# A change to a kernel

A Trainium2 kernel in raw Bass. Each change is traced through the code before it is run; then its result is given, and at the end why.

## The inputs

The reference program's inputs, by name, type and shape:

~~~text
x: float32 [32, 64, 256]
ctx_2048: float32 [32, 64, 256]
g_xattn: float32 [1]
g_ffn: float32 [1]
L0_xattn_gamma: float32 []
L0_ffn_router_weight: float32 [16, 256]
L0_ffn_router_bias: float32 [16]
L0_ffn_gate_up_proj: float32 [16, 256, 512]
L0_ffn_gate_up_proj_bias: float32 [16, 512]
L0_ffn_down_proj: float32 [16, 256, 256]
L0_ffn_down_proj_bias: float32 [16, 256]
~~~

## The kernel

This version passes the check below. Parts that the changes do not touch are left out, as marked.

~~~python
from contextlib import ExitStack
import concourse.bass as bass
from concourse import mybir
F32 = mybir.dt.float32
BF16 = mybir.dt.bfloat16
U32 = mybir.dt.uint32
I32 = mybir.dt.int32
ALU = mybir.AluOpType
ACT = mybir.ActivationFunctionType
AX = mybir.AxisListType
IndexOnAxis = bass.IndirectOffsetOnAxis
P = 128
EPS = 1e-5
ALPHA = 1.702
LIMIT = 7.0
HEADS = 8
TOPK = 4
MROW = 96
MB_PARTS = 3
def flamingo_gated_kernel(nc, x, ctx_in, g_xattn, g_ffn, gamma, router_w, router_b,
                          gate_up, gate_up_b, down, down_b, out):
    NB, CH, L = x.shape
    DH = CH // HEADS
    E, H, F2 = gate_up.shape
    D = F2 // 2
    TOK = NB * CH
    NT = TOK // P
    PAIRS = 2 * HEADS
    HC = H // P
    SCALE = float(DH) ** -0.5
    NPROD = 6
    STK = NPROD * DH
    REGION = P + TOK
    ROWS = E * REGION + P
    YSLOTS = 12
    PW = H + E
    MT = TOK * TOPK // P + E
    MWORDS = MT // 4 + 1
    SKIP = 2 * TOK * TOPK
    assert (P, L, MT % 4) == (2 * CH, H, 0)
    x_rows = x.rearrange("b c l -> (b c) l")
    ctx_rows = ctx_in.rearrange("b c l -> (b c) l")
    out_rows = out.rearrange("b c l -> (b c) l")
    stacks = nc.dram_tensor("stacks", [NT, 2 * NPROD, P, L], BF16, kind="Internal").ap()
    att_raw = nc.dram_tensor("att_raw", [NB * 2, P, L], F32, kind="Internal").ap()
    rden_dram = nc.dram_tensor("rden_dram", [NB * HEADS, L], F32, kind="Internal").ap()
    xd = nc.dram_tensor("xd", [ROWS, PW], F32, kind="Internal").ap()
    yd = nc.dram_tensor("yd", [TOPK * TOK, H], F32, kind="Internal").ap()
    with ExitStack() as stack:
        def sb(name, shape, dt):
            return stack.enter_context(nc.sbuf_tensor(name, shape, dt))
        def sem(name):
            return stack.enter_context(nc.semaphore(name))
        bank = [stack.enter_context(nc.psum_tensor(f"bank{i}", [P, 512], F32)) for i in range(8)]
        S1, ST = bank[0:2], bank[2:4]
        PV, MVB, HB, RB = bank[4:8]
        GU, XTB, ATB, YB = bank[0:2], bank[2], bank[3], bank[4:6]
        wgu = sb("wgu", [P, E, HC, F2], F32)
        wdn = sb("wdn", [P, E, HC, H], F32)
        xs = sb("xs", [P, NT, L], F32)
# ... lines 61 to 63 left out
        stk = area[:, 4096:12288].bitcast(BF16).rearrange("p (s two j l) -> p s two j l", s=4, two=2, j=HEADS)
# ... lines 65 to 68 left out
        vt = work[:, 4096:5120].rearrange("p (s c j v) -> p s c j v", s=2, c=2, j=PAIRS)
# ... lines 70 to 105 left out
        zpay = sb("zpay", [P, PW], F32)
        wr = sb("wr", [P, HC, E], F32)
# ... lines 108 to 118 left out
        seen = sb("seen", [P, 2, E], BF16)
# ... lines 120 to 123 left out
        gates = sb("gates", [P, 3], F32)
        minus_half = sb("minus_half", [P, 1], F32)
        ident = sb("ident", [P, P], F32)
        identb = sb("identb", [P, P], BF16)
        before = sb("before", [P, P], BF16)
        ones = sb("ones", [P, P], BF16)
        iota_i = work[:, 0:3 * TOPK * E].bitcast(I32).rearrange("p (n k e) -> p n k e", n=3, k=TOPK)
        iota_f = sb("iota_f", [P, 3, TOPK, E], F32)
        e_iota, k_base, e_region = iota_f[:, 0], iota_f[:, 1], iota_f[:, 2, 0]
        tok_i = sb("tok_i", [P, NT], I32)
        tok_f = sb("tok_f", [P, NT], F32)
# ... lines 135 to 137 left out
        cnt, tiles_of, ends, begins, base, started, done, held = (sb(n, [P, E], F32) for n in
            ("cnt", "tiles_of", "ends", "begins", "base", "started", "done", "held"))
# ... lines 140 to 145 left out
        tab_word = sb("tab_word", [1, MWORDS], I32)
        idxc = sb("idxc", [P, 4], U32)
        names = """passed x_in small_in w_in bias_in consts gates_ready wr_T wr_ready
            stats1 var1 var2 rstd1 q_ready k1_ready q1_ready kr_ready rem_ready k2_ready q2_ready split_ready stats1_link
            scores scores_T max_ready exp_ready pv_ready mpart_ready mpart_link m_T m_T_copied
            v_T v_T_copied o_copied rden_ready x1_ready x1_link stats2 stats2_link rstd2 h_ready h_T
            h_T_copied logits route_link route1 ranks route2 scattered counts table_link tile_rows_ready tile_rows_T table_ready stacks_set zpay_set late_link late_consts
            x_T x_T_copied gu_ready act_T act_T_copied y_ready y_copied biased gate_ready sig_ready act_link
            act_ready dest_ready wts_link wts_ready exp_w fin_ready rd_out zero_in x_in_late setup_link sum_link pow_link""".split()
        S = {n: sem(n) for n in names}
        parts_out = [sem(f"parts_out{i}") for i in range(2)]
        stk_in = [sem(f"stk_in{i}") for i in range(4)]
        mrow_in = [sem(f"mrow_in{i}") for i in range(4)]
        cs_in = [sem(f"cs_in{i}") for i in range(2)]
        cv_in = [sem(f"cv_in{i}") for i in range(2)]
# ... lines 161 to 165 left out
        y_out = [sem(f"y_out{i}") for i in range(4)]
        yk_in = [sem(f"yk_in{i}") for i in range(YSLOTS)]
        fin_out = sem("fin_out")
        class Step:
            def __init__(self, half, odd):
                self.half, self.odd, self.loop = half, odd, not isinstance(half, int)
            def on(self, lag):
                return self.loop or 0 <= 2 * self.half + self.odd - lag < NT
            def tile(self, lag):
                a, odd = divmod(self.odd - lag, 2)
                return 2 * self.half + 2 * a + odd, self.half + a, odd
            def least(self, v, small):
                return self.loop or v >= small
        LAST = NT + 5
        def steps(eng, body):
            for t in range(-2, 6):
                body(Step(t // 2, t % 2))
            with eng.Fori(3, 7) as half:
                body(Step(half, 0))
                body(Step(half, 1))
            for t in range(14, LAST):
                body(Step(t // 2, t % 2))
        def wait(eng, step, s, v):
            if step.least(v, 1):
                eng.wait_ge(s, v)
        def settle(eng):
            eng.sem_inc(S["passed"], 1)
        def chain(eng, s, per, u):
            count = [0]
            def link(ins):
                count[0] += 1
                assert count[0] <= per
                ins.then_inc(s, 1)
                eng.wait_ge(s, u * per + count[0])
            return link
        def chunk_loop(eng, body):
            for i in range(-1, 4):
                body(i // 4, i % 4)
            with eng.Fori(1, MT // 4 - 1) as quarter:
                for r in range(4):
                    body(quarter, r)
            for i in range(MT - 4, MT + 2):
                body(i // 4, i % 4)
        def etile(quarter, r, lag):
            a, slot = divmod(r - lag, 4)
            i = 4 * quarter + 4 * a + slot
            return i, quarter + a, slot, (not isinstance(i, int)) or 0 <= i < MT
        def tile_rows(rows, u):
            return rows[bass.ds(P * u, P)].rearrange("(a d) l -> d a l", d=DH)
        def experts_of(eng, quarter):
            held_word = eng.value_load(tab_word[0:1, bass.ds(quarter, 1)], min_val=0, max_val=2 ** 24 - 1)
            return lambda k: (held_word >> (4 * (k + 2))) & (E - 1)
        block = stack.enter_context(nc.Block())
        @block.sync
        def _(sp):
            for t in range(2):
                sp.dma_start(xs[:, t], tile_rows(x_rows, t)).then_inc(S["x_in"], 16)
            sp.dma_start(cs[:, 0], tile_rows(ctx_rows, 0)).then_inc(cs_in[0], 16)
            sp.dma_start(gates[:, 0:1], g_xattn.rearrange("(a b) -> a b", a=1).to_broadcast([P, 1])).then_inc(S["small_in"], 16)
            sp.dma_start(gates[:, 1:2], g_ffn.rearrange("(a b) -> a b", a=1).to_broadcast([P, 1])).then_inc(S["small_in"], 16)
            sp.dma_start(gates[:, 2:3], gamma.to_broadcast([P, 1])).then_inc(S["small_in"], 16)
            sp.dma_start(br[:], router_b.rearrange("(a e) -> a e", a=1).to_broadcast([P, E])).then_inc(S["small_in"], 16)
            sp.dma_start(wr_nat[:], router_w).then_inc(S["small_in"], 16)
            def stack_read(s, u, uh, r, b):
                sp.wait_ge(parts_out[r], 48 * (uh + 1))
                settle(sp)
                wait(sp, s, S["scores_T"], PAIRS * (u - 2) + HEADS * (b + 1))
                settle(sp)
                src = stacks[bass.ds(u, 1)].rearrange("o (two i) (d a) l -> (o i d) two a l", two=2, a=PAIRS)
                slot = 2 * r + b
                sp.dma_start(stk[0:STK, slot], src[:, :, HEADS * b:HEADS * (b + 1)]).then_inc(stk_in[slot], 16)
            def bias_load(to, rows, four):
                some = slice(4 * four, 4 * four + 4)
                sp.dma_start(to[:, some], rows[some].unsqueeze(0).to_broadcast([P, 4, rows.shape[1]])).then_inc(S["bias_in"], 16)
            def slot_bias(slot):
                sp.wait_ge(S["scores_T"], HEADS * (2 * NT - 3 + slot))
                bias_load(bias_gu, gate_up_b, slot)
            def body(s):
                t = None if s.loop else 2 * s.half + s.odd
                if s.on(3):
                    u, uh, r = s.tile(3)
                    sp.wait_ge(S["rden_ready"], u + 1)
                    settle(sp)
                    to = rden_dram[bass.ds(16 * u, 16)].rearrange("a (s i) -> (a s) i", s=8)
                    sp.dma_start(to, rden[:, r]).then_inc(S["rd_out"], 16)
                if s.on(0):
                    stack_read(s, *s.tile(0), 1)
                if s.on(-2) and (s.loop or t > -2):
                    u, uh, r = s.tile(-2)
                    wait(sp, s, S["rem_ready"], u - 1)
                    settle(sp)
                    sp.dma_start(cs[:, r], tile_rows(ctx_rows, u)).then_inc(cs_in[r], 16)
                if t == NT:
                    slot_bias(1)
                if s.on(-1):
                    u, uh, r = s.tile(-1)
# ... lines 262 to 272 left out
                if s.on(3):
                    u, uh, r = s.tile(3)
                    sp.wait_ge(S["rd_out"], 16 * (u + 1))
                    settle(sp)
                    wait(sp, s, S["x1_ready"], u)
# ... lines 278 to 280 left out
                if s.on(2):
                    u, uh, r = s.tile(2)
# ... lines 283 to 285 left out
                    wait(sp, s, S["rden_ready"], u - 1)
                    settle(sp)
                    sp.dma_start(den[:, r], src[DH].rearrange("a (s i) -> a s i", s=8)).then_inc(nat_in[r], 16)
                    wait(sp, s, S["x1_ready"], u - 1)
                    settle(sp)
                    sp.dma_start(nat[:, r], src[0:DH]).then_inc(nat_in[r], 16)
                if s.on(-1):
                    if t == -1:
                        sp.wait_ge(S["stacks_set"], 2)
                    stack_read(s, *s.tile(-1), 0)
                if t == NT:
                    bias_load(bias_dn, down_b, 0)
                if t == NT + 1:
                    slot_bias(3)
                if s.on(0):
                    expert = s.tile(0)[0]
                    if s.on(0) and (s.loop or expert > 0):
                        sp.wait_ge(S["m_T_copied"], 2 * expert + 1)
                        settle(sp)
                    sp.dma_start(wgu[:, expert], gate_up[expert].rearrange("(c p) f -> p c f", p=P)).then_inc(S["w_in"], 16)
                if s.on(0):
                    sp.dma_start(wdn[:, expert], down[expert].rearrange("(c p) f -> p c f", p=P)).then_inc(S["w_in"], 16)
                if t in range(4):
                    sp.wait_ge(S["zpay_set"], 1)
                    to = xd[4 * t * REGION:4 * (t + 1) * REGION].rearrange("(e r) f -> r e f", e=4)
                    sp.dma_start(to[0:P], zpay[:].unsqueeze(1).to_broadcast([P, 4, PW])).then_inc(S["zero_in"], 16)
                if t == 4:
                    sp.dma_start(xd[E * REGION:ROWS], zpay[:]).then_inc(S["zero_in"], 16)
                if t == NT - 2:
                    bias_load(bias_dn, down_b, 1)
                if t == NT - 1:
                    bias_load(bias_dn, down_b, 3)
                    slot_bias(0)
                if t == NT:
                    slot_bias(2)
            for t in range(2, NT):
                sp.dma_start(xs[:, t], tile_rows(x_rows, t)).then_inc(S["x_in_late"], 16)
            steps(sp, body)
            sp.wait_ge(S["tile_rows_ready"], 1)
            sp.wait_ge(S["zero_in"], 16 * (E // 4 + 1))
            for r in range(2):
                sp.wait_ge(sc_out[r], 16 * TOPK * NT // 2)
            def expert_loads(quarter, r):
                i, iq, slot, on = etile(quarter, r, -1)
                if on:
                    if not isinstance(iq, int) or iq >= 1:
                        sp.wait_ge(S["x_T"], i - 3)
                        sp.wait_ge(S["dest_ready"], i - 3)
                    row = sp.value_load(tab_row[0:1, bass.ds(i, 1)], min_val=0, max_val=ROWS - P)
                    sp.dma_start(xt[:, slot], xd[bass.ds(row, P)]).then_inc(xt_in[slot], 16)
            chunk_loop(sp, expert_loads)
            for r in range(4):
                sp.wait_ge(y_out[r], 16 * (MT // 4))
            yv = yd.rearrange("(k t p) f -> t p k f", k=TOPK, p=P)
            for u in range(YSLOTS):
                sp.dma_start(yk[:, u], yv[u]).then_inc(yk_in[u], 16)
            for u in range(NT):
                sp.wait_ge(S["fin_ready"], u + 1)
                if u + YSLOTS < NT:
                    sp.dma_start(yk[:, u], yv[u + YSLOTS]).then_inc(yk_in[u], 16)
                sp.dma_start(tile_rows(out_rows, u), xs[:, u]).then_inc(fin_out, 16)
            sp.wait_ge(fin_out, 16 * NT)
        @block.gpsimd
        def _(pool):
            link = chain(pool, S["setup_link"], 12, 0)
            link(nc.gpsimd.memset(zpay[:, 0:H], 0.0))
            nc.gpsimd.memset(zpay[:, H:PW].bitcast(U32), SKIP).then_inc(S["zpay_set"], 1)
            link(nc.gpsimd.memset(ident[:], 0.0))
            link(nc.gpsimd.affine_select(out=ident[:], in_=ident[:], compare_op=ALU.not_equal, fill=1.0, base=0,
                                         pattern=[[-1, P]], channel_multiplier=1))
            link(nc.gpsimd.tensor_copy(identb[:], ident[:]))
            link(nc.gpsimd.memset(ones[:], 1.0))
            link(nc.gpsimd.affine_select(out=before[:], in_=ones[:], compare_op=ALU.is_gt, fill=0.0, base=0,
                                         pattern=[[1, P]], channel_multiplier=-1))
            nc.gpsimd.memset(minus_half[:], -0.5)
            nc.gpsimd.memset(vt[:, :, :, :, DH:2 * DH], 1.0)
            nc.gpsimd.memset(seen[:], 0.0)
            nc.gpsimd.iota(iota_i[:, 0], pattern=[[0, TOPK], [1, E]], base=0, channel_multiplier=0)
            nc.gpsimd.iota(iota_i[:, 1], pattern=[[TOK, TOPK], [0, E]], base=0, channel_multiplier=0)
            nc.gpsimd.iota(iota_i[:, 2], pattern=[[0, TOPK], [REGION, E]], base=P, channel_multiplier=0)
            link(nc.gpsimd.iota(tok_i[:], pattern=[[P, NT]], base=0, channel_multiplier=1))
            nc.gpsimd.tensor_copy(iota_f[:], iota_i[:])
            link(nc.gpsimd.tensor_copy(tok_f[:], tok_i[:]))
            nc.gpsimd.tensor_copy(tok_f[:], tok_f[:]).then_inc(S["consts"], 1)
            def late_consts():
                nc.gpsimd.memset(stk[:, :, 0].bitcast(F32), 0.0).then_inc(S["stacks_set"], 1)
                nc.gpsimd.memset(etab[:], 0.0)
                nc.gpsimd.memset(upto[:], 1.0)
                nc.gpsimd.tensor_scalar(minus_row[:], tok_f[:, 0:1], float(-P), float(-P), ALU.mult, ALU.add)
                nc.gpsimd.tensor_copy(tile_no[:], tok_f[:, 0:1]).then_inc(S["late_link"], 1)
                pool.wait_ge(S["late_link"], 1)
                nc.gpsimd.affine_select(out=upto[:], in_=upto[:], compare_op=ALU.is_ge, fill=0.0, base=0,
                                        pattern=[[1, E], [-1, E]], channel_multiplier=0).then_inc(S["late_consts"], 1)
            def rstd(rs, u, r, got, done):
                pool.wait_ge(got, u + 1)
                settle(pool)
                nc.gpsimd.tensor_tensor(rs[:, r, 1:2], rs[:, r, 0:1], minus_half[:], ALU.pow).then_inc(done, 1)
            def max_parts(s, b):
                n = 2 * s.tile(0)[0] + b
                b = b % 2
                pool.wait_ge(S["max_ready"], HEADS * (n + 1))
                link = chain(pool, S["mpart_link"], 3, n)
                wait(pool, s, S["m_T"], n - 1)
                settle(pool)
                link(nc.gpsimd.tensor_copy(mpart[:, b, 0], mx[:, b]))
                link(nc.gpsimd.tensor_tensor(mrem[:, b], mx[:, b], mpart[:, b, 0], ALU.subtract))
                settle(pool)
                link(nc.gpsimd.tensor_copy(mpart[:, b, 1], mrem[:, b]))
                nc.gpsimd.tensor_tensor(mpart[:, b, 2], mrem[:, b], mpart[:, b, 1], ALU.subtract).then_inc(S["mpart_ready"], 1)
            def scatter_rows(s, choices):
                u, uh, r = s.tile(5)
                pool.wait_ge(S["route2"], u + 1)
                settle(pool)
                for k in choices:
                    nc.gpsimd.indirect_dma_start(out=xd, out_offset=IndexOnAxis(slots[:, r, k:k + 1], 0),
                                                 in_=pay[:, r], in_offset=None).then_inc(sc_out[r], 16)
            def body(s):
                if not s.loop and 2 * s.half + s.odd == -1:
                    late_consts()
                if s.on(1):
                    max_parts(s, -1)
                if s.on(4):
                    u, uh, r = s.tile(4)
                    rstd(rs2, u, r, S["var2"], S["rstd2"])
                if s.on(5):
                    scatter_rows(s, (0,))
                if s.on(-2):
                    u, uh, r = s.tile(-2)
                    pool.wait_ge(S["k1_ready"], u + 1)
                    nc.gpsimd.tensor_tensor(kr[:], cs[:, r], parts[:, r, K1], ALU.subtract).then_inc(S["kr_ready"], 1)
                    rstd(rs1, u, r, S["var1"], S["rstd1"])
                if s.on(0):
                    max_parts(s, 0)
                if s.on(3):
                    u, uh, r = s.tile(3)
                    pool.wait_ge(nat_in[r], 32 * (uh + 1))
                    pool.wait_ge(rdb_in, 16 * (u + 1))
                    link = chain(pool, S["x1_link"], 1, u)
                    link(nc.gpsimd.tensor_tensor(nat[:, r], nat[:, r], rdb[:], ALU.mult))
                    nc.gpsimd.tensor_tensor(xs[:, u], xs[:, u], nat[:, r], ALU.add).then_inc(S["x1_ready"], 1)
                if s.on(-2):
                    u, uh, r = s.tile(-2)
                    pool.wait_ge(S["q1_ready"], u + 1)
                    nc.gpsimd.tensor_tensor(qf[:], qf[:], parts[:, r, Q1], ALU.subtract).then_inc(S["rem_ready"], 1)
                if s.on(5):
                    scatter_rows(s, (1,))
                if s.on(-2):
                    u, uh, r = s.tile(-2)
                    pool.wait_ge(S["k2_ready"], u + 1)
                    nc.gpsimd.tensor_tensor(parts[:, r, K3], kr[:], parts[:, r, K2], ALU.subtract)
                    pool.wait_ge(S["q2_ready"], u + 1)
                    nc.gpsimd.tensor_tensor(parts[:, r, Q3], qf[:], parts[:, r, Q2], ALU.subtract).then_inc(S["split_ready"], 1)
                if s.on(5):
                    scatter_rows(s, (2, 3))
            steps(pool, body)
            def scatter(quarter, r):
                i, iq, slot, on = etile(quarter, r, 2)
                if on:
                    pool.wait_ge(S["y_copied"], i + 1)
                    settle(pool)
                    nc.gpsimd.indirect_dma_start(out=yd, out_offset=IndexOnAxis(idxc[:, slot:slot + 1], 0),
                                                 in_=ysb[:, slot], in_offset=None, bounds_check=TOPK * TOK - 1,
                                                 oob_is_err=False).then_inc(y_out[slot], 16)
            chunk_loop(pool, scatter)
        @block.scalar
        def _(act_e):
            act_e.wait_ge(S["small_in"], 80)
            nc.scalar.activation(gates[:, 0:2], gates[:, 0:2], ACT.Tanh).then_inc(S["gates_ready"], 1)
            act_e.wait_ge(S["wr_T"], 1)
            nc.scalar.copy(wr[:], HB[:, 0:HC * E].rearrange("p (c e) -> p c e", c=HC)).then_inc(S["wr_ready"], 1)
            def body(s):
                for b in range(2):
                    for j in range(HEADS):
                        if s.on(1):
                            u = s.tile(1)[0]
                            n = PAIRS * u + HEADS * b + j
                            act_e.wait_ge(S["scores_T"], n + 1)
                            wait(act_e, s, S["pv_ready"], 2 * (2 * u + b - 1) + j // 4 + 1)
                            nc.scalar.activation(prob[:, j], ST[j % 2][:], ACT.Exp, scale=SCALE).then_inc(S["exp_ready"], 1)
                        at = HEADS * b + j
                        if s.on(-2):
                            u, uh, r = s.tile(-2)
                            if at == 5:
                                act_e.wait_ge(cs_in[r], 16 * (uh + 1))
                                wait(act_e, s, parts_out[r], 48 * uh)
                                wait(act_e, s, S["split_ready"], u)
                                nc.scalar.copy(parts[:, r, K1], cs[:, r]).then_inc(S["k1_ready"], 1)
                            if at == 10:
                                act_e.wait_ge(S["q_ready"], u + 1)
                                nc.scalar.copy(parts[:, r, Q1], qf[:]).then_inc(S["q1_ready"], 1)
                            if at == 9:
                                act_e.wait_ge(S["kr_ready"], u + 1)
                                nc.scalar.copy(parts[:, r, K2], kr[:]).then_inc(S["k2_ready"], 1)
                            if at == 13:
                                act_e.wait_ge(S["rem_ready"], u + 1)
                                nc.scalar.copy(parts[:, r, Q2], qf[:]).then_inc(S["q2_ready"], 1)
                        if at == 8 and s.on(0):
                            t, th, r = s.tile(0)
                            act_e.wait_ge(S["v_T"], t + 1)
                            wait(act_e, s, S["pv_ready"], 4 * (t - 1))
                            nc.scalar.copy(vt[:, r, :, :, 0:DH],
                                           HB[:, 0:2 * P].rearrange("p (c j v) -> p c j v", c=2, j=PAIRS)).then_inc(S["v_T_copied"], 1)
                        if j == 3 and (s.on(0) if b else s.on(1)):
                            n = 2 * s.tile(0)[0] + b - 1
                            rm = (b - 1) % 2
                            slot = (2 * s.odd + b - 1) % 4
                            act_e.wait_ge(S["m_T"], n + 1)
                            wait(act_e, s, mrow_in[(slot - 2) % 4], 16 * ((s.half if 2 * s.odd + b - 1 >= 0 else s.half - 1) + (1 if slot >= 2 else 0)))
                            nc.scalar.copy(mT[:, rm], MVB[0:MB_PARTS * PAIRS, 0:P // 2].bitcast(BF16)).then_inc(S["m_T_copied"], 1)
                        if j == 3 and (s.on(1) if b else s.on(2)):
                            n = 2 * s.tile(0)[0] + b - 3
                            act_e.wait_ge(S["pv_ready"], 2 * (n + 1))
                            wait(act_e, s, o_out, 16 * n)
                            nc.scalar.copy(osb[:], PV[:]).then_inc(S["o_copied"], 1)
                        if j == 4:
                            if s.on(0) if b else s.on(1):
                                n = 2 * s.tile(0)[0] + b - 1
                                slot = (2 * s.odd + b - 1) % 4
                                act_e.wait_ge(S["m_T_copied"], n + 1)
                                act_e.dma_start(stk[MROW:MROW + MB_PARTS, slot, 0], mT[:, (b - 1) % 2]).then_inc(mrow_in[slot], 16)
                            if s.on(1) if b else s.on(2):
                                n = 2 * s.tile(0)[0] + b - 3
                                act_e.wait_ge(S["o_copied"], n + 1)
                                act_e.dma_start(att_raw[bass.ds(2 * n, 2)].rearrange("a p l -> p a l"),
                                                osb[:].rearrange("p (a l) -> p a l", a=2)).then_inc(o_out, 16)
                        if at == 7 and s.on(4):
                            u = s.tile(4)[0]
                            act_e.wait_ge(S["h_T"], u + 1)
                            wait(act_e, s, S["logits"], u)
                            nc.scalar.copy(hT[:], HB[:, 2 * P:4 * P].rearrange("p (c q) -> p c q", c=HC)).then_inc(S["h_T_copied"], 1)
            steps(act_e, body)
            act_e.wait_ge(S["wts_link"], 1)
            nc.scalar.activation(wts[:], wts[:], ACT.Exp).then_inc(S["exp_w"], 1)
            def expert_act(quarter, r):
                i, iq, slot, on = etile(quarter, r, -1)
                if on:
                    act_e.wait_ge(S["x_T"], i + 1)
                    if not isinstance(i, int) or i >= 2:
                        act_e.wait_ge(S["gu_ready"], i - 1)
                    nc.scalar.copy(xT[:, slot % 2], XTB[:, 0:H]).then_inc(S["x_T_copied"], 1)
                i, iq, slot, on = etile(quarter, r, 0)
                if on:
                    act_e.wait_ge(S["gate_ready"], i + 1)
                    if not isinstance(i, int) or i >= 2:
                        act_e.wait_ge(S["act_ready"], i - 1)
                    nc.scalar.activation(glu[:, slot % 2], gub[:, slot % 2, :, 0], ACT.Sigmoid, scale=ALPHA).then_inc(S["sig_ready"], 1)
                i, iq, slot, on = etile(quarter, r, 1)
                if on:
                    act_e.wait_ge(S["act_T"], i + 1)
                    if not isinstance(i, int) or i >= 2:
                        act_e.wait_ge(S["y_ready"], i - 1)
                    nc.scalar.copy(actT[:, slot % 2], ATB[:, 0:D]).then_inc(S["act_T_copied"], 1)
            chunk_loop(act_e, expert_act)
        @block.vector
        def _(dve):
            nc.vector.memset(PV[:], 0.0)
            nc.vector.memset(stk[:, :, 1].bitcast(U32), 0xBF80BF80).then_inc(S["stacks_set"], 1)
            dve.wait_ge(S["consts"], 1)
            dve.wait_ge(S["gates_ready"], 1)
            nc.vector.tensor_tensor(gates[:, 2:3], gates[:, 0:1], gates[:, 2:3], ALU.mult).then_inc(S["gates_ready"], 1)
            dve.wait_ge(S["gates_ready"], 2)
            def route(s, at):
                u, uh, r = s.tile(4)
                if s.on(4):
                    done = 10 * u
                    if at == 10:
                        dve.wait_ge(S["logits"], u + 1)
                        nc.vector.tensor_tensor(lg[:], RB[:, 0:E], br[:], ALU.add).then_inc(S["route_link"], 1)
                    if at == 11:
                        dve.wait_ge(S["route_link"], done + 1)
                        settle(dve)
                        nc.vector.max(best[:], lg[:]).then_inc(S["route_link"], 1)
                    if at == 12:
                        dve.wait_ge(S["route_link"], done + 2)
                        nc.vector.tensor_copy(top[:, bass.ds(u, 1)], best[:].unsqueeze(1))
                        nc.vector.max_index(tidx[:], best[:], lg[:]).then_inc(S["route_link"], 1)
                        dve.wait_ge(S["route_link"], done + 3)
                        nc.vector.tensor_copy(tidf[:], tidx[:, 0:TOPK]).then_inc(S["route_link"], 1)
                    if at == 13:
                        dve.wait_ge(S["route_link"], done + 4)
                        nc.vector.tensor_tensor(hot[:], e_iota, tidf[:].unsqueeze(2).to_broadcast([P, TOPK, E]),
                                                ALU.is_equal).then_inc(S["route_link"], 1)
                    if at == 14:
                        dve.wait_ge(S["route_link"], done + 5)
                        with nc.allow_low_precision("counts up to 16"):
                            nc.vector.tensor_reduce(pick[:, r], hot[:].rearrange("p k e -> p e k"), AX.X, ALU.add).then_inc(S["route_link"], 1)
                        nc.vector.tensor_tensor(tmp[:], hot[:], k_base, ALU.mult).then_inc(S["route_link"], 1)
                    if at == 15:
                        dve.wait_ge(S["route_link"], done + 7)
                        nc.vector.tensor_tensor(seen[:, 1 - r], seen[:, r], pick[:, r], ALU.add).then_inc(S["route1"], 1)
                        nc.vector.tensor_reduce(dst[:], tmp[:].rearrange("p k e -> p e k"), AX.X, ALU.add).then_inc(S["route_link"], 1)
                u, uh, r = s.tile(5)
                if s.on(5):
                    done = 10 * u + 8
                    if at == 0:
                        dve.wait_ge(S["route_link"], done)
                        settle(dve)
                        nc.vector.tensor_scalar(pay[:, r, H:PW].bitcast(U32), dst[:], tok_f[:, bass.ds(u, 1)], None, ALU.add)
                    if at == 2:
                        dve.wait_ge(S["ranks"], u + 1)
                        nc.vector.tensor_tensor(slot_base[:], RB[:, E:2 * E], e_region, ALU.add).then_inc(S["route_link"], 1)
                    if at == 3:
                        dve.wait_ge(S["route_link"], done + 1)
                        nc.vector.tensor_tensor(tmp[:], hot[:], slot_base[:].unsqueeze(1).to_broadcast([P, TOPK, E]),
                                                ALU.mult).then_inc(S["route_link"], 1)
                    if at == 4:
                        dve.wait_ge(S["route_link"], done + 2)
                        with nc.allow_low_precision("whole numbers under 2 ** 24"):
                            nc.vector.tensor_reduce(slots[:, r], tmp[:], AX.X, ALU.add).then_inc(S["route2"], 1)
            def body(s):
                for at in range(PAIRS):
                    b, j = divmod(at, HEADS)
                    if s.on(0):
                        t = s.tile(0)[0]
                        dve.wait_ge(S["scores"], PAIRS * t + at + 1)
                        if j == 0:
                            wait(dve, s, S["mpart_ready"], 2 * t + b - 1)
                        nc.vector.tensor_reduce(mx[:, b, 2 * j:2 * j + 2], S1[j % 2][:].rearrange("p (c l) -> p c l", c=2),
                                                AX.X, ALU.max).then_inc(S["max_ready"], 1)
                    if s.on(4) and at == 0:
                        u, uh, r = s.tile(4)
                        dve.wait_ge(S["x1_ready"], u + 1)
                        nc.vector.bn_stats(st2[:], xs[:, u]).then_inc(S["stats2_link"], 1)
                    if s.on(4) and at == 1:
                        u, uh, r = s.tile(4)
                        dve.wait_ge(S["stats2_link"], u + 1)
                        settle(dve)
                        nc.vector.bn_aggr(mv2[:, r], st2[:]).then_inc(S["stats2"], 1)
                    if s.on(-2) and at == 5:
                        u, uh, r = s.tile(-2)
                        dve.wait_ge(S["x_in"], 32)
                        if s.loop or u >= 2:
                            dve.wait_ge(S["x_in_late"], 16 * (NT - 2))
                        nc.vector.bn_stats(st1[:], xs[:, u]).then_inc(S["stats1_link"], 1)
                    if s.on(-2) and at == 6:
                        u, uh, r = s.tile(-2)
                        dve.wait_ge(S["stats1_link"], u + 1)
                        settle(dve)
                        nc.vector.bn_aggr(mv1[:, r], st1[:]).then_inc(S["stats1"], 1)
                    if s.on(4) and at == 2:
                        u, uh, r = s.tile(4)
                        dve.wait_ge(S["stats2"], u + 1)
                        nc.vector.tensor_scalar(rs2[:, r, 0:1], mv2[:, r, 1:2], EPS, None, ALU.add).then_inc(S["var2"], 1)
                    if s.on(-2) and at == 7:
                        u, uh, r = s.tile(-2)
                        dve.wait_ge(S["stats1"], u + 1)
                        nc.vector.tensor_scalar(rs1[:, r, 0:1], mv1[:, r, 1:2], EPS, None, ALU.add).then_inc(S["var1"], 1)
                    if s.on(4) and at == 4:
                        u, uh, r = s.tile(4)
                        dve.wait_ge(S["rstd2"], u + 1)
                        wait(dve, s, sc_out[r], 16 * TOPK * uh)
                        nc.vector.tensor_scalar(pay[:, r, 0:H], xs[:, u], mv2[:, r, 0:1], rs2[:, r, 1:2],
                                                ALU.subtract, ALU.mult).then_inc(S["h_ready"], 1)
                    if s.on(-2) and at == 9:
                        u, uh, r = s.tile(-2)
                        dve.wait_ge(S["rstd1"], u + 1)
                        wait(dve, s, S["split_ready"], u)
                        nc.vector.tensor_scalar(qf[:], xs[:, u], mv1[:, r, 0:1], rs1[:, r, 1:2],
                                                ALU.subtract, ALU.mult).then_inc(S["q_ready"], 1)
                    if s.on(2) and at == 13:
                        u, uh, r = s.tile(2)
                        dve.wait_ge(nat_in[r], 32 * (uh + 1))
                        wait(dve, s, S["rd_out"], 16 * (u - 1))
                        nc.vector.reciprocal(rden[:, r], den[:, r]).then_inc(S["pow_link"], 1)
                    if s.on(2) and at == 14:
                        u, uh, r = s.tile(2)
                        dve.wait_ge(S["pow_link"], u + 1)
                        nc.vector.tensor_scalar(rden[:, r], rden[:, r], gates[:, 2:3], None, ALU.mult).then_inc(S["rden_ready"], 1)
                    route(s, at)
# ... lines 655 to 675 left out
            nc.vector.tensor_scalar(ntab[:, 3:4], ntab[:, 0:1], float(E - 1), None, ALU.min).then_inc(S["tile_rows_T"], 1)
            dve.wait_ge(S["tile_rows_T"], 2)
            nc.vector.tensor_copy(tab_row[:], MVB[0:1, 0:MT]).then_inc(S["tile_rows_ready"], 1)
            link(nc.vector.tensor_copy(etab[:, 2:MT + 2], MVB[0:1, P:P + MT]))
            def tile_of_word(k):
                return etab[:, k:k + 4 * (MWORDS - 1) + 1:4]
# ... lines 682 to 684 left out
            nc.vector.scalar_tensor_tensor(tab_word[:], word[:], 16.0, tile_of_word(0), ALU.mult, ALU.add).then_inc(S["table_ready"], 1)
# ... lines 686 to 691 left out
            nc.vector.tensor_tensor(wts[:], wts[:], wsum[:].unsqueeze(2).to_broadcast([P, NT, TOPK]), ALU.mult).then_inc(S["wts_ready"], 1)
# ... lines 693 to 705 left out
                    nc.vector.tensor_copy(idxc[:, slot:slot + 1], xt[:, slot, bass.ds(e + H, 1)].bitcast(U32)).then_inc(S["dest_ready"], 1)
# ... lines 707 to 724 left out
                    nc.vector.scalar_tensor_tensor(act[:, slot % 2], up, 1.0, glu[:, slot % 2], ALU.add, ALU.mult).then_inc(S["act_ready"], 1)
# ... lines 726 to 737 left out
        def _(pe):
# ... lines 739 to 744 left out
            def value_product(s, n, lag, b, quad, c):
                u, uh, r = s.tile(lag)
# ... lines 747 to 758 left out
            def body(s):
                t = s.tile(0)[0]
                for at in range(PAIRS):
                    b, j = divmod(at, HEADS)
                    if s.on(1):
                        u, uh, r = s.tile(1)
# ... lines 765 to 774 left out
                    if s.on(0):
                        t, th, r = s.tile(0)
# ... lines 777 to 785 left out
                    if at == 0 and s.on(5):
                        u, uh, r = s.tile(5)
                        pe.wait_ge(S["route1"], u + 1)
                        nc.tensor.matmul(RB[:, E:2 * E], before[:], pick[:, r], start=True, stop=False)
                        nc.tensor.matmul(RB[:, E:2 * E], ones[:], seen[:, r], start=False, stop=True).then_inc(S["ranks"], 1)
                    if at == 4 and s.on(0):
                        t, th, r = s.tile(0)
# ... lines 793 to 805 left out
                    if at == 6 and s.on(4):
                        u, uh, r = s.tile(4)
# ... lines 808 to 812 left out
                    if at == 9 and s.on(4):
                        u = s.tile(4)[0]
# ... lines 815 to 827 left out
            nc.tensor.matmul(RB[:, 0:E], ones[:], seen[:, NT % 2], start=True, stop=True).then_inc(S["counts"], 1)
            pe.wait_ge(S["tile_rows_T"], 1)
            nc.tensor.transpose(MVB[0:1, 0:MT], ntab[0:MT, 2:3], ident[0:MT, 0:MT])
            nc.tensor.transpose(MVB[0:1, P:P + MT], ntab[0:MT, 3:4], ident[0:MT, 0:MT]).then_inc(S["tile_rows_T"], 1)
# ... lines 832 to 874 left out
_INS = ["x", "ctx_2048", "g_xattn", "g_ffn", "L0_xattn_gamma", "L0_ffn_router_weight", "L0_ffn_router_bias",
        "L0_ffn_gate_up_proj", "L0_ffn_gate_up_proj_bias", "L0_ffn_down_proj", "L0_ffn_down_proj_bias"]
def kernel(**inputs):
# ... lines 878 to 882 left out
    for name in _INS:
# ... lines 884 to 887 left out
        args.append(nc.dram_tensor(f"in_{name}", a.shape, mybir.dt.from_np(a.dtype), kind="ExternalInput").ap())
    out = nc.dram_tensor("out_x", inputs["x"].shape, F32, kind="ExternalOutput").ap()
# ... lines 890 to 893 left out
~~~

## The check

Each version is built for the chip and then run in the instruction-level simulator with its race detector on. The run must end, and the outputs must be finite and agree with the reference within bounds. A version can fail by a data race, a semaphore race, a deadlock, NaN or inf, wrong values, a read of memory that it has not written, or a refusal by the build. The simulator fills memory that was never written with NaN and refuses most reads of bytes that still belong to an earlier tile.

## Change 1, to the kernel above

~~~diff
--- before.py
+++ after.py
@@ -34,10 +34,10 @@
     ROWS = E * REGION + P
     YSLOTS = 12
     PW = H + E
-    MT = TOK * TOPK // P + E
-    MWORDS = MT // 4 + 1
+    MT = (TOK * TOPK - E) // P + E
+    MWORDS = (MT + 5) // 4
     SKIP = 2 * TOK * TOPK
-    assert (P, L, MT % 4) == (2 * CH, H, 0)
+    assert (P, L) == (2 * CH, H)
     x_rows = x.rearrange("b c l -> (b c) l")
     ctx_rows = ctx_in.rearrange("b c l -> (b c) l")
     out_rows = out.rearrange("b c l -> (b c) l")
@@ -149,9 +149,9 @@
             stats1 var1 var2 rstd1 q_ready k1_ready q1_ready kr_ready rem_ready k2_ready q2_ready split_ready stats1_link
             scores scores_T max_ready exp_ready pv_ready mpart_ready mpart_link m_T m_T_copied
             v_T v_T_copied o_copied rden_ready x1_ready x1_link stats2 stats2_link rstd2 h_ready h_T
-            h_T_copied logits route_link route1 ranks route2 scattered counts table_link tile_rows_ready tile_rows_T table_ready stacks_set zpay_set late_link late_consts
+            h_T_copied logits route_link route1 ranks route2 scattered counts table_link tile_rows_ready tile_rows_T table_ready stacks_set half_set zpay_set late_link late_consts
             x_T x_T_copied gu_ready act_T act_T_copied y_ready y_copied biased gate_ready sig_ready act_link
-            act_ready dest_ready wts_link wts_ready exp_w fin_ready rd_out zero_in x_in_late setup_link sum_link pow_link""".split()
+            act_ready dest_ready wts_link wts_ready exp_w fin_ready rd_out zero_in x_in_next x_in_late setup_link sum_link pow_link""".split()
         S = {n: sem(n) for n in names}
         parts_out = [sem(f"parts_out{i}") for i in range(2)]
         stk_in = [sem(f"stk_in{i}") for i in range(4)]
@@ -201,10 +201,11 @@
         def chunk_loop(eng, body):
             for i in range(-1, 4):
                 body(i // 4, i % 4)
-            with eng.Fori(1, MT // 4 - 1) as quarter:
+            last = (MT - 1) // 4
+            with eng.Fori(1, last) as quarter:
                 for r in range(4):
                     body(quarter, r)
-            for i in range(MT - 4, MT + 2):
+            for i in range(4 * last, MT + 2):
                 body(i // 4, i % 4)
         def etile(quarter, r, lag):
             a, slot = divmod(r - lag, 4)
@@ -218,9 +219,11 @@
         block = stack.enter_context(nc.Block())
         @block.sync
         def _(sp):
-            for t in range(2):
-                sp.dma_start(xs[:, t], tile_rows(x_rows, t)).then_inc(S["x_in"], 16)
+            sp.dma_start(xs[:, 0], tile_rows(x_rows, 0)).then_inc(S["x_in"], 16)
             sp.dma_start(cs[:, 0], tile_rows(ctx_rows, 0)).then_inc(cs_in[0], 16)
+            sp.dma_start(xs[:, 1], tile_rows(x_rows, 1)).then_inc(S["x_in"], 16)
+            for t in (2, 3):
+                sp.dma_start(xs[:, t], tile_rows(x_rows, t)).then_inc(S["x_in_next"], 16)
             sp.dma_start(gates[:, 0:1], g_xattn.rearrange("(a b) -> a b", a=1).to_broadcast([P, 1])).then_inc(S["small_in"], 16)
             sp.dma_start(gates[:, 1:2], g_ffn.rearrange("(a b) -> a b", a=1).to_broadcast([P, 1])).then_inc(S["small_in"], 16)
             sp.dma_start(gates[:, 2:3], gamma.to_broadcast([P, 1])).then_inc(S["small_in"], 16)
@@ -250,6 +253,9 @@
                     sp.dma_start(to, rden[:, r]).then_inc(S["rd_out"], 16)
                 if s.on(0):
                     stack_read(s, *s.tile(0), 1)
+                if t == 0:
+                    for v in range(4, NT):
+                        sp.dma_start(xs[:, v], tile_rows(x_rows, v)).then_inc(S["x_in_late"], 16)
                 if s.on(-2) and (s.loop or t > -2):
                     u, uh, r = s.tile(-2)
                     wait(sp, s, S["rem_ready"], u - 1)
@@ -289,14 +295,14 @@
                     wait(sp, s, S["x1_ready"], u - 1)
                     settle(sp)
                     sp.dma_start(nat[:, r], src[0:DH]).then_inc(nat_in[r], 16)
+                if t == NT + 2:
+                    slot_bias(3)
                 if s.on(-1):
                     if t == -1:
                         sp.wait_ge(S["stacks_set"], 2)
                     stack_read(s, *s.tile(-1), 0)
                 if t == NT:
                     bias_load(bias_dn, down_b, 0)
-                if t == NT + 1:
-                    slot_bias(3)
                 if s.on(0):
                     expert = s.tile(0)[0]
                     if s.on(0) and (s.loop or expert > 0):
@@ -318,8 +324,6 @@
                     slot_bias(0)
                 if t == NT:
                     slot_bias(2)
-            for t in range(2, NT):
-                sp.dma_start(xs[:, t], tile_rows(x_rows, t)).then_inc(S["x_in_late"], 16)
             steps(sp, body)
             sp.wait_ge(S["tile_rows_ready"], 1)
             sp.wait_ge(S["zero_in"], 16 * (E // 4 + 1))
@@ -335,7 +339,7 @@
                     sp.dma_start(xt[:, slot], xd[bass.ds(row, P)]).then_inc(xt_in[slot], 16)
             chunk_loop(sp, expert_loads)
             for r in range(4):
-                sp.wait_ge(y_out[r], 16 * (MT // 4))
+                sp.wait_ge(y_out[r], 16 * ((MT + 3 - r) // 4))
             yv = yd.rearrange("(k t p) f -> t p k f", k=TOPK, p=P)
             for u in range(YSLOTS):
                 sp.dma_start(yk[:, u], yv[u]).then_inc(yk_in[u], 16)
@@ -347,28 +351,29 @@
             sp.wait_ge(fin_out, 16 * NT)
         @block.gpsimd
         def _(pool):
-            link = chain(pool, S["setup_link"], 12, 0)
-            link(nc.gpsimd.memset(zpay[:, 0:H], 0.0))
+            nc.gpsimd.memset(minus_half[:], -0.5).then_inc(S["half_set"], 1)
+            pool.wait_ge(S["half_set"], 1)
+            nc.gpsimd.memset(stk[:, :, 0].bitcast(F32), 0.0).then_inc(S["stacks_set"], 1)
+            nc.gpsimd.memset(zpay[:, 0:H], 0.0)
             nc.gpsimd.memset(zpay[:, H:PW].bitcast(U32), SKIP).then_inc(S["zpay_set"], 1)
-            link(nc.gpsimd.memset(ident[:], 0.0))
-            link(nc.gpsimd.affine_select(out=ident[:], in_=ident[:], compare_op=ALU.not_equal, fill=1.0, base=0,
-                                         pattern=[[-1, P]], channel_multiplier=1))
-            link(nc.gpsimd.tensor_copy(identb[:], ident[:]))
-            link(nc.gpsimd.memset(ones[:], 1.0))
-            link(nc.gpsimd.affine_select(out=before[:], in_=ones[:], compare_op=ALU.is_gt, fill=0.0, base=0,
-                                         pattern=[[1, P]], channel_multiplier=-1))
-            nc.gpsimd.memset(minus_half[:], -0.5)
-            nc.gpsimd.memset(vt[:, :, :, :, DH:2 * DH], 1.0)
-            nc.gpsimd.memset(seen[:], 0.0)
-            nc.gpsimd.iota(iota_i[:, 0], pattern=[[0, TOPK], [1, E]], base=0, channel_multiplier=0)
-            nc.gpsimd.iota(iota_i[:, 1], pattern=[[TOK, TOPK], [0, E]], base=0, channel_multiplier=0)
-            nc.gpsimd.iota(iota_i[:, 2], pattern=[[0, TOPK], [REGION, E]], base=P, channel_multiplier=0)
-            link(nc.gpsimd.iota(tok_i[:], pattern=[[P, NT]], base=0, channel_multiplier=1))
-            nc.gpsimd.tensor_copy(iota_f[:], iota_i[:])
-            link(nc.gpsimd.tensor_copy(tok_f[:], tok_i[:]))
-            nc.gpsimd.tensor_copy(tok_f[:], tok_f[:]).then_inc(S["consts"], 1)
-            def late_consts():
-                nc.gpsimd.memset(stk[:, :, 0].bitcast(F32), 0.0).then_inc(S["stacks_set"], 1)
+            def constants():
+                link = chain(pool, S["setup_link"], 12, 0)
+                link(nc.gpsimd.memset(ident[:], 0.0))
+                link(nc.gpsimd.affine_select(out=ident[:], in_=ident[:], compare_op=ALU.not_equal, fill=1.0, base=0,
+                                             pattern=[[-1, P]], channel_multiplier=1))
+                link(nc.gpsimd.tensor_copy(identb[:], ident[:]))
+                link(nc.gpsimd.memset(ones[:], 1.0))
+                link(nc.gpsimd.affine_select(out=before[:], in_=ones[:], compare_op=ALU.is_gt, fill=0.0, base=0,
+                                             pattern=[[1, P]], channel_multiplier=-1))
+                nc.gpsimd.memset(vt[:, :, :, :, DH:2 * DH], 1.0)
+                nc.gpsimd.memset(seen[:], 0.0)
+                nc.gpsimd.iota(iota_i[:, 0], pattern=[[0, TOPK], [1, E]], base=0, channel_multiplier=0)
+                nc.gpsimd.iota(iota_i[:, 1], pattern=[[TOK, TOPK], [0, E]], base=0, channel_multiplier=0)
+                nc.gpsimd.iota(iota_i[:, 2], pattern=[[0, TOPK], [REGION, E]], base=P, channel_multiplier=0)
+                link(nc.gpsimd.iota(tok_i[:], pattern=[[P, NT]], base=0, channel_multiplier=1))
+                nc.gpsimd.tensor_copy(iota_f[:], iota_i[:])
+                link(nc.gpsimd.tensor_copy(tok_f[:], tok_i[:]))
+                nc.gpsimd.tensor_copy(tok_f[:], tok_f[:]).then_inc(S["consts"], 1)
                 nc.gpsimd.memset(etab[:], 0.0)
                 nc.gpsimd.memset(upto[:], 1.0)
                 nc.gpsimd.tensor_scalar(minus_row[:], tok_f[:, 0:1], float(-P), float(-P), ALU.mult, ALU.add)
@@ -400,15 +405,17 @@
                     nc.gpsimd.indirect_dma_start(out=xd, out_offset=IndexOnAxis(slots[:, r, k:k + 1], 0),
                                                  in_=pay[:, r], in_offset=None).then_inc(sc_out[r], 16)
             def body(s):
-                if not s.loop and 2 * s.half + s.odd == -1:
-                    late_consts()
+                t = None if s.loop else 2 * s.half + s.odd
+                tail = not s.loop and t > NT
+                if t == -1:
+                    constants()
                 if s.on(1):
                     max_parts(s, -1)
                 if s.on(4):
                     u, uh, r = s.tile(4)
                     rstd(rs2, u, r, S["var2"], S["rstd2"])
                 if s.on(5):
-                    scatter_rows(s, (0,))
+                    scatter_rows(s, range(TOPK) if tail else (0,))
                 if s.on(-2):
                     u, uh, r = s.tile(-2)
                     pool.wait_ge(S["k1_ready"], u + 1)
@@ -427,7 +434,7 @@
                     u, uh, r = s.tile(-2)
                     pool.wait_ge(S["q1_ready"], u + 1)
                     nc.gpsimd.tensor_tensor(qf[:], qf[:], parts[:, r, Q1], ALU.subtract).then_inc(S["rem_ready"], 1)
-                if s.on(5):
+                if s.on(5) and not tail:
                     scatter_rows(s, (1,))
                 if s.on(-2):
                     u, uh, r = s.tile(-2)
@@ -435,7 +442,7 @@
                     nc.gpsimd.tensor_tensor(parts[:, r, K3], kr[:], parts[:, r, K2], ALU.subtract)
                     pool.wait_ge(S["q2_ready"], u + 1)
                     nc.gpsimd.tensor_tensor(parts[:, r, Q3], qf[:], parts[:, r, Q2], ALU.subtract).then_inc(S["split_ready"], 1)
-                if s.on(5):
+                if s.on(5) and not tail:
                     scatter_rows(s, (2, 3))
             steps(pool, body)
             def scatter(quarter, r):
@@ -449,11 +456,13 @@
             chunk_loop(pool, scatter)
         @block.scalar
         def _(act_e):
-            act_e.wait_ge(S["small_in"], 80)
-            nc.scalar.activation(gates[:, 0:2], gates[:, 0:2], ACT.Tanh).then_inc(S["gates_ready"], 1)
-            act_e.wait_ge(S["wr_T"], 1)
-            nc.scalar.copy(wr[:], HB[:, 0:HC * E].rearrange("p (c e) -> p c e", c=HC)).then_inc(S["wr_ready"], 1)
             def body(s):
+                if not s.loop and 2 * s.half + s.odd == -1:
+                    act_e.wait_ge(S["small_in"], 80)
+                    nc.scalar.activation(gates[:, 0:2], gates[:, 0:2], ACT.Tanh).then_inc(S["gates_ready"], 1)
+                if not s.loop and 2 * s.half + s.odd == 0:
+                    act_e.wait_ge(S["wr_T"], 1)
+                    nc.scalar.copy(wr[:], HB[:, 0:HC * E].rearrange("p (c e) -> p c e", c=HC)).then_inc(S["wr_ready"], 1)
                 for b in range(2):
                     for j in range(HEADS):
                         if s.on(1):
@@ -539,11 +548,6 @@
         @block.vector
         def _(dve):
             nc.vector.memset(PV[:], 0.0)
-            nc.vector.memset(stk[:, :, 1].bitcast(U32), 0xBF80BF80).then_inc(S["stacks_set"], 1)
-            dve.wait_ge(S["consts"], 1)
-            dve.wait_ge(S["gates_ready"], 1)
-            nc.vector.tensor_tensor(gates[:, 2:3], gates[:, 0:1], gates[:, 2:3], ALU.mult).then_inc(S["gates_ready"], 1)
-            dve.wait_ge(S["gates_ready"], 2)
             def route(s, at):
                 u, uh, r = s.tile(4)
                 if s.on(4):
@@ -593,6 +597,13 @@
                         with nc.allow_low_precision("whole numbers under 2 ** 24"):
                             nc.vector.tensor_reduce(slots[:, r], tmp[:], AX.X, ALU.add).then_inc(S["route2"], 1)
             def body(s):
+                if not s.loop and 2 * s.half + s.odd == -1:
+                    nc.vector.memset(stk[:, :, 1].bitcast(U32), 0xBF80BF80).then_inc(S["stacks_set"], 1)
+                if not s.loop and 2 * s.half + s.odd == 1:
+                    dve.wait_ge(S["consts"], 1)
+                    dve.wait_ge(S["gates_ready"], 1)
+                    nc.vector.tensor_tensor(gates[:, 2:3], gates[:, 0:1], gates[:, 2:3], ALU.mult).then_inc(S["gates_ready"], 1)
+                    dve.wait_ge(S["gates_ready"], 2)
                 for at in range(PAIRS):
                     b, j = divmod(at, HEADS)
                     if s.on(0):
@@ -613,9 +624,12 @@
                         nc.vector.bn_aggr(mv2[:, r], st2[:]).then_inc(S["stats2"], 1)
                     if s.on(-2) and at == 5:
                         u, uh, r = s.tile(-2)
-                        dve.wait_ge(S["x_in"], 32)
-                        if s.loop or u >= 2:
-                            dve.wait_ge(S["x_in_late"], 16 * (NT - 2))
+                        if s.loop or u >= 4:
+                            dve.wait_ge(S["x_in_late"], 16 * (NT - 4))
+                        elif u >= 2:
+                            dve.wait_ge(S["x_in_next"], 32)
+                        else:
+                            dve.wait_ge(S["x_in"], 32)
                         nc.vector.bn_stats(st1[:], xs[:, u]).then_inc(S["stats1_link"], 1)
                     if s.on(-2) and at == 6:
                         u, uh, r = s.tile(-2)
~~~

### Trace

**Step 1. Hunks in order.**
- Constants: `MT`, `MWORDS`, and the assert loses `MT % 4`.
- Names: `half_set` and `x_in_next` are added.
- `chunk_loop`: new bounds through `last`.
- sync start: order of the `xs`/`cs` loads; `xs[2]`, `xs[3]` count on `x_in_next`; the rest move to step 0 on `x_in_late`.
- sync body: `slot_bias(3)` moves from t = NT+1 to NT+2.
- `y_out` waits become per slot.
- Pool: `minus_half` first with `half_set`; the `stk[:, :, 0]` memset moves before the steps; `zpay` loses its link; the other constants join the late ones in `constants()` at t = -1.
- Pool body: tail scatters are grouped.
- ACT: the tanh goes to t = -1, the `wr` copy to t = 0.
- DVE: the `stk[:, :, 1]` memset goes to t = -1, the `consts`/`gates` block to t = 1; the `x_in` waits split three ways.

**Step 2. Sizes.** `P == 2 * CH` gives CH = 64 and DH = 8. The S1 bank of 512 seen as `c=2` gives L = 256. One expert per `on(0)` step and the fixed loop bounds fit NT = 16 and E = 16. Old MT is 64 + 16 = 80. New MT is 8176 // 128 + 16 = 79. Sixteen experts sharing 8192 rows need at most (8192 + 16·127)/128 = 79.9 tiles, so 79 suffices. MWORDS is 21 before and 84 // 4 = 21 after. The width of `etab` is declared in left-out lines; the stride slices that read it keep their extent because MWORDS is unchanged.

**Step 3. `chunk_loop`.** `last` = 78 // 4 = 19. The prologue is -1..3, the Fori runs quarters 1..18 (4..75), the tail is 76..80. Lag -1 in the loop's last trip is tile 76 < 79. In the tail, lag -1 gives 77 and 78, then 79 is off. Lag 2 at i = 80 scatters tile 78, the last. Nothing is skipped or doubled. A word index of 20, should one be read, is inside 21.

Scatter counts per slot: tiles 0..76, 77 and 78 give 20 each for slots 0, 1 and 2; slot 3 ends at 75 with 19. The waits compute 82//4, 81//4, 80//4, 79//4 = 20, 20, 20, 19. Equal.

**Step 4. The `xs` loads.** u = 0, 1 wait `x_in` 32, met only when both loads are complete. u = 2, 3 wait 32 on `x_in_next`, two loads. u ≥ 4 waits 16·12, and `range(4, NT)` issues 12. Does DVE at step 2 (u = 4) block the issue? SP issues at step 0 after `stack_read` of tile 0, which needs `parts_out` of tile 0; its `scores_T` target is negative and skipped. No cycle shows. Later `xs` users follow DVE's `bn_stats`.

**Step 5. `slot_bias(3)`.** Its target is 8·(2·16 - 3 + 3) = 256, all the transposed scores, which PE produces by step 16. At step 18 SP waits for this after `on(3)` work for u = 15. Nothing printed needs that load sooner.

**Step 6. Could the moved constants deadlock?** Pool step -2 needs `k1_ready` (ACT, which needs only `cs_in`) and `var1` (DVE, no longer behind `consts`). ACT steps -2 and -1 no longer wait on `wr_T`. Pool thus reaches t = -1 and raises `consts`; PE's preamble may wait there (left out). ACT then meets `wr_T` at t = 0. `stacks_set` gets one from Pool and one from DVE at t = -1, before SP's wait for 2 can hold anyone in a circle. The counts of `gates_ready` run 1 at ACT step -1, 2 at DVE step 1, first used at step 2.

**Step 7. The `wr` copy against the next HB writer.** ACT reads `HB[:, 0:32]` at t = 0, while tile 0's V transposes land in `HB[:, 0:256]` in PE's step 0. Is there an order? That rests on where PE waits for `wr_ready`, which is in left-out lines. It stays open and carries no verdict.

**Step 8. `minus_half` and `zpay`.** `rstd` on Pool reads `minus_half`; the memset raises `half_set` and Pool waits on it, closed. The `zpay[:, 0:H]` memset has no increment, and the next memset, over the same partitions, raises `zpay_set`. Each core takes its share of one instruction before its share of the next, so the second's completion follows the first; `vt` and `seen` rely on the same before `consts`.

**Step 9. Reads inside `constants()`.** The chained pairs are `ident`, `identb`, `ones`, `before`, then `link(iota(tok_i))`, then `link(tensor_copy(tok_f, tok_i))`: 7 links of at most 12. After them comes

`nc.gpsimd.tensor_copy(tok_f[:], tok_f[:]).then_inc(S["consts"], 1)`

which writes `tok_f` again. Pool does not wait on `consts`. Then come memsets of `etab` and `upto`, then

`nc.gpsimd.tensor_scalar(minus_row[:], tok_f[:, 0:1], ...)` and `nc.gpsimd.tensor_copy(tile_no[:], tok_f[:, 0:1])`.

Both read what the self-copy writes. What ordered them before? The old `late_consts` ran after Pool's step -2. There Pool waited on `q1_ready`, which ACT raises after `q_ready`, which DVE raised only after its opening `dve.wait_ge(S["consts"], 1)`. That chain made the self-copy complete before the reads. Now DVE's wait sits at t = 1, and the readers directly follow the writer. The last link wait covers only the earlier copy from `tok_i`; `late_link` is waited on only after the reads.

Does Pool order suffice? The Trainium skill says consecutive Pool instructions are no barrier between cores, and that completion gates only those who wait on the semaphore. Here writer and reader share partitions, so each core sees its own order, and the value copied is the same value; the numbers would likely be right. The check's detector is another matter: this kernel puts a wait on every same-partition Pool dependency, such as `ident` memset to `affine_select`, `x1_link` for `nat`, and `half_set`. The two memsets in between add no semaphore edge.

**Step 10. Remaining places.** `iota_f` reads `iota_i` after a linked later iota, fine. `iota_i` lies in `work[:, 0:192]`, now written at t = -1; other tenants of that range are left out. DVE's route constants are first used at t = 4, after its `consts` wait at t = 1. The ones in `vt` reach PE after Pool's `mpart_ready`, later in Pool's order. Tail scatters wait `route2` with this step's `rstd` already issued, so DVE can reach it.

**Step 11. Weighing.** The bounds, counts and start-up order hold as printed. The one printed lost edge is the `tok_f` self-copy against the reads for `minus_row` and `tile_no`, met on every schedule at Pool's step -1. The HB question is a second possible race. The forecast is a data race report, with doubt because same-core order makes the values right.

Verdict before the run: it fails with a data race (chance of passing: 35 in 100).

### Result

The version failed with a data race.

~~~text
RaceCondition: Single-core race (core 0)
READ(tok_f) without proper synchronization with prior op WRITE(tok_f) which is Pool instruction #28, but this READ is only synchronized with Pool instructions through #27.
Prior Instruction I-968 :  PL TensorCopy wait:S[setup_link]>=7 out=[dt.float32@tok_f_set:[[16, 128], [1, 16]]] in=[dt.float32@tok_f_set:[[16, 128], [1, 16]]]  update:S[consts]++1
Current Instruction I-971 :  PL TensorScalarPtr out=[dt.float32@minus_row_set:[[1, 128], [1, 1]]] in=[dt.float32@tok_f_set:[[16, 128], [1, 1]], -128, -128] op0=AluOpType.mult reverse0=False op1=AluOpType.add reverse1=False apply_transpose=False is_tensor_scalar_addr=False is_scalar_tensor_tensor=False is_tensor_tensor_scan=False negate_second_output=False 
~~~

## Trying a fix

Step 9 found this fault. I-968, Pool instruction #28, is the `tok_f` self-copy that raises `consts`; I-971 is the `minus_row` read, covered only through #27 by `setup_link` 7. A Pool wait on `consts` must stand before both reads, `tile_no` included.

~~~diff
--- before.py
+++ after.py
@@ -375,4 +375,5 @@
                 link(nc.gpsimd.tensor_copy(tok_f[:], tok_i[:]))
                 nc.gpsimd.tensor_copy(tok_f[:], tok_f[:]).then_inc(S["consts"], 1)
+                pool.wait_ge(S["consts"], 1)
                 nc.gpsimd.memset(etab[:], 0.0)
                 nc.gpsimd.memset(upto[:], 1.0)
~~~

The wait counts the self-copy itself, so both later reads of `tok_f` are ordered. Only that copy raises `consts`, once in the printed lines, and it waits on nothing but Pool's own links, so no circle arises. The remaining doubt is a second fault hidden by the early stop: the `wr` copy against the next writer of `HB`, or `iota_i` in `work` against a tenant in left-out lines. A pass is more likely than not. Chance of passing: 77 in 100.

The patched version passed the check.

The run confirms that the added wait on `consts` closes the reported pair and that no second fault shows in the simulator; the patched version was not run on a chip. For the check the patch cures the fault, and every part of the change stays. It orders slightly more than the fault needs: the memsets of `etab` and `upto` now also wait for the self-copy, though only the two reads after them need it. No other printed place needs mending.

## Why change 1 failed

The deciding rule comes from the message: a Pool read must be synchronized with the Pool write it follows, and queue order does not count as that.

Before the change, `late_consts` ran after Pool's step -2. There Pool waited on `var1` and `q1_ready`, and DVE's part in both came after its opening `dve.wait_ge(S["consts"], 1)`.

By the code, a chip gets the right values (not run): the self-copy writes back what the already awaited copy from `tok_i` stored, and both operands start at partition 0, so each core touches only its own bytes. The Trainium skill states its hazard for partitions that a different core wrote.

On a chip. Only the checker objects to this; by the code and the pages no harm to the result on a chip follows (not run).

The trace in hindsight. Step 9 decided it and holds: it names the writer, the readers, the missing wait and the chain through DVE that ordered them before. Recounted and in agreement: 7 links, MT 79, MWORDS 21, `last` 19, scatter counts 20, 20, 20, 19, `x_in_late` 16·12, bias target 256.

Step 7 left the `wr` copy out of `HB` open on left-out lines, and step 11 called it a second possible race. The patched version keeps those lines and passes, so the simulator finds no race there. Steps 6 and 10 leaned on left-out PE lines and `work` tenants; the pass answers those for the simulator too.

To carry over. When a change moves another engine's wait, or joins two setup blocks on Pool, look for same-engine pairs of write and read that were ordered only by a round trip through that engine. Check that an increment by the writer, or by a later compute instruction of the same queue, is awaited before the read, either directly or through another engine, or that an explicit drain stands between the two.
